# A change to a kernel

A Trainium2 kernel in raw Bass. Each change is traced through the code before it is run; then its result is given, and at the end why.

## The inputs

From the reference program:

~~~python
kernel_name = 'mk_dlrm_tower_d1_rec_r8_7b9e46'
~~~

The reference program's inputs, by name, type and shape:

~~~text
dense_ctx: float32 [512, 16]
ids: int32 [512, 32]
tbl_0: float32 [1000, 32]
tbl_1: float32 [12500, 32]
tbl_2: float32 [1000, 32]
tbl_3: float32 [12500, 32]
tbl_4: float32 [12500, 32]
tbl_5: float32 [1250, 32]
tbl_6: float32 [1250, 32]
tbl_7: float32 [12500, 32]
tbl_8: float32 [1000, 32]
tbl_9: float32 [12500, 32]
tbl_10: float32 [12500, 32]
tbl_11: float32 [125000, 32]
tbl_12: float32 [1250, 32]
tbl_13: float32 [12500, 32]
tbl_14: float32 [1250, 32]
tbl_15: float32 [125000, 32]
tbl_16: float32 [12500, 32]
tbl_17: float32 [1250, 32]
tbl_18: float32 [125000, 32]
tbl_19: float32 [12500, 32]
tbl_20: float32 [12500, 32]
tbl_21: float32 [1250, 32]
tbl_22: float32 [12500, 32]
tbl_23: float32 [12500, 32]
tbl_24: float32 [125000, 32]
tbl_25: float32 [12500, 32]
tbl_26: float32 [1000, 32]
tbl_27: float32 [125000, 32]
tbl_28: float32 [1000, 32]
tbl_29: float32 [1000, 32]
tbl_30: float32 [1250, 32]
tbl_31: float32 [125000, 32]
W_top1: float32 [272, 512]
b_top1: float32 [512]
W_top2: float32 [512, 256]
b_top2: float32 [256]
W_top3: float32 [256, 1]
L0_rec_filter_0: float32 [1, 1024, 128]
L0_rec_filter_1: float32 [1, 4096, 128]
~~~

## The kernel

This version passes the check below.

~~~python
from contextlib import ExitStack
import concourse.bass as bass
from concourse import mybir
F32 = mybir.dt.float32
F32R = mybir.dt.float32r
I32 = mybir.dt.int32
ALU = mybir.AluOpType
ACT = mybir.ActivationFunctionType
AXX = mybir.AxisListType.X
P = 128
B, F, D = 512, 32, 32
N1 = N2 = 128
DENSE = 16
H1, H2 = 512, 256
Q = P // F
TD = 4
COLS = TD * P
BLOCKS = B // P
PER_BLOCK = D // TD
NT = BLOCKS * PER_BLOCK
HG = COLS // N2
G = F // HG
WAYS = 2
ED = TD // WAYS
STEPS = G * WAYS
PER_STEP = HG * ED
UNITS = G * PER_STEP
J = 5
REST = ["vector", "vector", "vector", "vector", "vector"]
GATHER_TILES = 6
K1T = 3
STAGE = 9
X_T = 11
X_REP = 11
PRODUCT = [16, 18, 20, 22, 24]
Z1_HI = [17, 19, 21, 23, 25]
Z1_LO = [18, 20, 22, 24, 26]
LAYER1 = [20, 22, 24, 26, 28]
CUR1_HI = 27
CUR1_LO = 28
SUM1 = 30
SCALE = 29
SUM2_V = 2
SUM2_P = 6
BANKS = [(n - 0) % (2 * STEPS) % 3 for n in range(2 * STEPS)]
TERMS = 4
TERMS_AT = [n % TERMS for n in range(2 * (G - 1))]
def since(places, n):
    return next(k for k in range(1, len(places) + 1) if places[n - k] == places[n])
def rests(engine, tile, j):
    return REST.count(engine) * tile + REST[:j + 1].count(engine)
def live(tile):
    return not isinstance(tile, int) or 0 <= tile < NT
def due(n):
    return not isinstance(n, int) or n > 0
def tower(nc, a, tables, out):
    with ExitStack() as ctx:
        def sb(name, shape, dt=F32):
            return ctx.enter_context(nc.sbuf_tensor(name, shape, dt))
        def ps(name, shape=(P, COLS)):
            return ctx.enter_context(nc.psum_tensor(name, list(shape), F32))
        def sem(name):
            return ctx.enter_context(nc.semaphore(name))
        ids = sb("ids_sb", [P, BLOCKS, F], I32)
        next_ids = sb("next_ids", [P, F], I32)
        next_rows = sb("next_rows", [P, F, D])
        rows = sb("rows", [P, BLOCKS, F, D])
        ident = sb("ident_sb", [P, P])
        w1 = sb("w1", [P, J, N1])
        w1_back = sb("w1_back", [P, J, N1])
        w1_hi = sb("w1_hi", [P, J, N1], F32R)
        w1_lo = sb("w1_lo", [P, J - 1, N1], F32R)
        w2 = sb("w2", [P, G, COLS])
        w2_hi = sb("w2_hi", [P, G, COLS], F32R)
        w2_lo = sb("w2_lo", [P, G, COLS], F32R)
        dense = sb("dense_sb", [DENSE, B])
        bias1 = sb("bias1", [P, H1 // P])
        bias2 = sb("bias2", [P, H2 // P])
        w_top1 = sb("w_top1_sb", [P, K1T, H1])
        w_top2 = sb("w_top2_sb", [P, H1 // P, H2])
        w_top3 = sb("w_top3_sb", [P, H2 // P])
        staged = sb("staged", [P, TD, Q, F])
        x_rep = sb("x_rep", [P, COLS])
        rolled = sb("rolled", [P, J, COLS])
        z1 = sb("z1", [P, J, COLS])
        z1_hi = sb("z1_hi", [P, J, COLS], F32R)
        z1_lo = sb("z1_lo", [P, J, COLS], F32R)
        cur1_hi = sb("cur1_hi", [P, 2, COLS], F32R)
        cur1_lo = sb("cur1_lo", [P, 2, COLS], F32R)
        sum1 = sb("sum1", [P, BLOCKS, COLS])
        scale = sb("scale", [P, 2, F, TD])
        acc2_v = sb("acc2_v", [P, 2, ED, N2])
        terms = sb("terms", [P, TERMS, ED, HG, N2])
        acc4_p = sb("acc4_p", [P, 2, ED, HG, N2])
        acc2_p = sb("acc2_p", [P, 2, ED, N2])
        sum2_v = sb("sum2_v", [P, BLOCKS, ED, N2])
        sum2_p = sb("sum2_p", [P, BLOCKS, ED, N2])
        sums = sb("sums", [P, 2, B])
        hid1 = sb("hid1", [P, H1 // P, B])
        hid2 = sb("hid2", [P, H2 // P, B])
        y_row = sb("y_row", [1, B])
        mixed = [[ps(f"mixed{i}{c}") for c in range(ED)] for i in range(3)]
        x_t = ps("x_t")
        acc1 = ps("acc1")
        *banks_h1, h2_0, h2_1, bank_y = [x_t, *mixed[2], *mixed[0], *mixed[1]]
        banks_h2 = [h2_0, h2_1]
        s_ids = sem("s_ids")
        s_ident = sem("s_ident")
        s_w1_in = sem("s_w1_in")
        s_w2_in = sem("s_w2_in")
        s_top_in = sem("s_top_in")
        s_gather = sem("s_gather")
        s_out = sem("s_out")
        s_w2_hi = sem("s_w2_hi")
        s_w2_lo = sem("s_w2_lo")
        s_w1 = sem("s_w1")
        s_w1_hi = sem("s_w1_hi")
        s_w1_lo = sem("s_w1_lo")
        s_zeroed = sem("s_zeroed")
        s_next_ids = sem("s_next_ids")
        s_rows = sem("s_rows")
        s_staged = sem("s_staged")
        s_x_t = sem("s_x_t")
        s_x_rep = sem("s_x_rep")
        s_rolled = [sem(f"s_rolled{j}") for j in range(J)]
        s_scale = sem("s_scale")
        s_z1 = sem("s_z1")
        s_z1_hi = sem("s_z1_hi")
        s_z1_lo_v = sem("s_z1_lo_v")
        s_z1_lo_p = sem("s_z1_lo_p")
        s_l1 = sem("s_l1")
        s_cur1_hi = sem("s_cur1_hi")
        s_cur1_lo = sem("s_cur1_lo")
        s_sum1 = sem("s_sum1")
        s_mixed = sem("s_mixed")
        s_added_v = sem("s_added_v")
        s_terms = sem("s_terms")
        s_added_p = sem("s_added_p")
        s_last_terms = sem("s_last_terms")
        s_folded = sem("s_folded")
        s_sum2_v = sem("s_sum2_v")
        s_sum2_p = sem("s_sum2_p")
        s_sums1 = sem("s_sums1")
        s_turned = sem("s_turned")
        s_sums2 = sem("s_sums2")
        s_h1 = sem("s_h1")
        s_hid1 = sem("s_hid1")
        s_h2 = sem("s_h2")
        s_hid2 = sem("s_hid2")
        s_y = sem("s_y")
        s_y_row = sem("s_y_row")
        LAST = NT // 2 - 1
        T1 = STEPS
        def over_pairs(eng, pair_of_tiles):
            pair_of_tiles(-1)
            pair_of_tiles(0)
            with eng.Fori(1, LAST) as pair:
                pair_of_tiles(pair)
            pair_of_tiles(LAST)
        def layer1_work(pair, p, s, at):
            first = at < STEPS
            if at % STEPS != s or not live(2 * pair + p + (2 if first else 1)):
                return []
            if first:
                return [(2 * pair + p + 2, pair + 1, p)]
            return [(2 * pair + p + 1, pair + p, 1 - p)]
        def coordinates(pair, p):
            return (pair % (PER_BLOCK // 2)) * 2 * TD + p * TD
        def rows_of(pair, p):
            return rows[:, bass.ds(pair // (PER_BLOCK // 2), 1), :, bass.ds(coordinates(pair, p), TD)]
        def z1_lo_ready(eng, tile, j):
            engine = REST[j]
            eng.wait_ge({"vector": s_z1_lo_v, "pool": s_z1_lo_p}[engine], rests(engine, tile, j))
        def take_rest1(eng, tile, j):
            eng.wait_ge(s_z1_hi, J * tile + j + 1)
            dest, some = (z1_lo, slice(0, P)) if j < J - 1 else (z1_hi, slice(F, 2 * F))
            return eng.tensor_tensor(dest[some, j], z1[some, j], z1_hi[some, j].bitcast(F32),
                                     ALU.subtract)
        def add_relu(eng, total, src, pair):
            part = total[:, bass.ds(pair // (PER_BLOCK // 2), 1)]
            if len(part.shape) == 4:
                part = part.rearrange("p o d n -> p (o d) n")
            else:
                part = part.rearrange("p o c -> p (o c)")
            return eng.scalar_tensor_tensor(out=part, in0=src, scalar=0.0, in1=part,
                                            op0=ALU.max, op1=ALU.add)
        block = ctx.enter_context(nc.Block())
        @block.sync
        def _(sp):
            sp.dma_start(ids[:], a["ids"]).then_inc(s_ids, 16)
            sp.dma_start(ident[:], a["ident"]).then_inc(s_ident, 16)
            sp.dma_start(w1[:].rearrange("p j n -> p (j n)"), a["w1_forth"]).then_inc(s_w1_in, 16)
            sp.dma_start(w1_back[:].rearrange("p j n -> p (j n)"), a["w1_back"]).then_inc(
                s_w1_in, 16)
            sp.dma_start(w2[:], a["w2"]).then_inc(s_w2_in, 16)
            sp.dma_start(dense[:], a["dense"]).then_inc(s_top_in, 16)
            sp.dma_start(bias1[:], a["b_top1"]).then_inc(s_top_in, 16)
            sp.dma_start(bias2[:], a["b_top2"]).then_inc(s_top_in, 16)
            sp.dma_start(w_top3[:], a["w_top3"]).then_inc(s_top_in, 16)
            sp.dma_start(w_top1[:, 0:2], a["w_top1"][0:2 * P].rearrange("(k p) n -> p k n", p=P)
                         ).then_inc(s_top_in, 16)
            sp.dma_start(w_top1[0:DENSE, 2], a["w_top1"][2 * P:]).then_inc(s_top_in, 16)
            sp.dma_start(w_top2[:], a["w_top2"].rearrange("(k p) n -> p k n", p=P)).then_inc(
                s_top_in, 16)
            def shift(tile):
                sp.wait_ge(s_x_rep, tile + 1)
                for j in range(J - 1):
                    if due(tile):
                        sp.wait_ge(s_z1, J * (tile - 1) + j + 1)
                    for q in range(Q):
                        k = Q * j + q
                        sp.dma_start(rolled[F * q:F * (q + 1), j], x_rep[k:k + F]).then_inc(
                            s_rolled[j], 16)
                if due(tile):
                    sp.wait_ge(s_z1, J * tile)
                sp.dma_start(rolled[0:3 * F, J - 1], x_rep[F // 2:F // 2 + 3 * F]).then_inc(
                    s_rolled[J - 1], 16)
            shift(0)
            with sp.Fori(1, NT) as tile:
                shift(tile)
            sp.wait_ge(s_y_row, 1)
            sp.dma_start(out, y_row[:]).then_inc(s_out, 16)
            sp.wait_ge(s_out, 16)
        TOP_IN = 7 * 16
        @block.gpsimd
        def _(pool):
            def gather(dest, of_ids, fields):
                for f in fields:
                    nc.gpsimd.indirect_dma_start(
                        out=dest[:, f, :], out_offset=None, in_=tables[f],
                        in_offset=bass.IndirectOffsetOnAxis(ap=of_ids[:, f:f + 1], axis=0),
                    ).then_inc(s_gather, 16)
            def take_ids(t):
                nc.gpsimd.tensor_copy(
                    next_ids[:], ids[:, bass.ds(t, 1)].rearrange("p o f -> p (o f)")
                ).then_inc(s_next_ids, 1)
                pool.wait_ge(s_next_ids, t)
                pool.wait_ge(s_rows, t)
            def move_rows(t):
                pool.wait_ge(s_gather, 16 * F * (t + 1))
                nc.gpsimd.tensor_copy(rows[:, bass.ds(t, 1)].rearrange("p o f d -> p (o f) d"),
                                      next_rows[:]).then_inc(s_rows, 1)
            def add_terms(tile, par, g):
                step = G * tile + g
                pool.wait_ge(s_terms, step + 1)
                if g > 1:
                    pool.wait_ge(s_added_p, (G - 1) * tile + g - 1)
                nc.gpsimd.tensor_tensor(acc4_p[:, par], acc4_p[:, par], terms[:, TERMS_AT[(G - 1) * par + g - 1]],
                                        ALU.add).then_inc(s_added_p, 1)
            def fold(tile, par):
                pool.wait_ge(s_added_p, (G - 1) * (tile + 1))
                nc.gpsimd.tensor_tensor(acc4_p[:, par, :, 0:2], acc4_p[:, par, :, 0:2],
                                        acc4_p[:, par, :, 2:4], ALU.add).then_inc(s_folded, 1)
                pool.wait_ge(s_folded, 2 * tile + 1)
                if due(tile - 1):
                    pool.wait_ge(s_sum2_p, tile - 1)
                nc.gpsimd.tensor_tensor(acc2_p[:, par], acc4_p[:, par, :, 0],
                                        acc4_p[:, par, :, 1], ALU.add).then_inc(s_folded, 1)
            def tile_work(pair, p, gathers=()):
                tile = 2 * pair + p
                for s in range(STEPS):
                    for j in range(J):
                        for u, _, _ in layer1_work(pair, p, s, Z1_LO[j]):
                            if REST[j] == "pool":
                                take_rest1(nc.gpsimd, u, j).then_inc(s_z1_lo_p, 1)
                    is_last = isinstance(tile, int) and tile == NT - 1 and s == STEPS - 1
                    if live(tile) and s % WAYS == 1 and s > 1 and not is_last:
                        add_terms(tile, p, s // WAYS)
                    if s == 1 and live(tile - 1):
                        fold(tile - 1, 1 - p)
                    if s % WAYS == 1 and gathers:
                        gather(next_rows, next_ids, gathers[s // WAYS])
            pool.wait_ge(s_ids, 16)
            gather(rows[:, 0], ids[:, 0], range(F))
            pool.wait_ge(s_gather, 16 * F)
            pool.sem_inc(s_rows, 1)
            tile_work(-1, 1)
            def block_of_tiles(t):
                spots = GATHER_TILES * G
                take_ids(t + 1)
                for k in range(PER_BLOCK):
                    some = [range(F * n // spots, F * (n + 1) // spots)
                            for n in range(k * G, (k + 1) * G)] if k < GATHER_TILES else ()
                    if k == GATHER_TILES:
                        move_rows(t + 1)
                    tile_work(t * (PER_BLOCK // 2) + k // 2, k % 2, some)
            block_of_tiles(0)
            with pool.Fori(1, BLOCKS - 1) as t:
                block_of_tiles(t)
            first = (BLOCKS - 1) * PER_BLOCK // 2
            with pool.Fori(first, LAST) as pair:
                tile_work(pair, 0)
                tile_work(pair, 1)
            tile_work(LAST, 0)
            tile_work(LAST, 1)
        @block.scalar
        def _(act):
            act.wait_ge(s_w2_in, 16)
            for g in range(0, G, 2):
                nc.scalar.activation(w2_hi[:, g:g + 2], w2[:, g:g + 2], ACT.Copy).then_inc(
                    s_w2_hi, 1)
            act.wait_ge(s_w1, 1)
            nc.scalar.activation(w1_hi[:], w1[:], ACT.Copy).then_inc(s_w1_hi, 1)
            def stage(tile, pair, p):
                act.wait_ge(s_rows, pair // (PER_BLOCK // 2) + 1)
                if due(tile):
                    act.wait_ge(s_x_t, tile)
                src = rows_of(pair, p).rearrange("p o f d -> p d o f")
                nc.scalar.activation(staged[:], src.to_broadcast([P, TD, Q, F]),
                                     ACT.Copy).then_inc(s_staged, 1)
            def copy_scale(tile, pair, p):
                nc.scalar.activation(scale[:, p],
                                     rows_of(pair, p).rearrange("p o f d -> p (o f) d"),
                                     ACT.Copy).then_inc(s_scale, 1)
            def copy_x(tile):
                act.wait_ge(s_x_t, tile + 1)
                if due(tile):
                    act.wait_ge(s_z1, J * tile)
                nc.scalar.activation(x_rep[:], x_t[:], ACT.Copy).then_inc(s_x_rep, 1)
            def round_z1(tile, j):
                act.wait_ge(s_z1, J * tile + j + 1)
                nc.scalar.activation(z1_hi[:, j], z1[:, j], ACT.Copy).then_inc(s_z1_hi, 1)
            def relu_hi(tile, par):
                act.wait_ge(s_l1, J * (tile + 1))
                if due(tile - 1):
                    act.wait_ge(s_mixed, STEPS * (tile - 1))
                nc.scalar.activation(cur1_hi[:, par], acc1[:], ACT.Relu).then_inc(s_cur1_hi, 1)
            def make_terms(tile, par, s):
                g = s // WAYS
                act.wait_ge(s_mixed, STEPS * tile + s + 1)
                act.wait_ge(s_scale, tile + 1)
                if g == 0 and due(tile - 1):
                    act.wait_ge(s_folded, 2 * (tile - 1))
                if g > 0:
                    place = (G - 1) * par + g - 1
                    readers = (G - 1) * tile + g - since(TERMS_AT, place)
                    if due(readers):
                        act.wait_ge(s_added_p, readers)
                for c in range(ED):
                    for hh in range(HG):
                        h, d = HG * g + hh, ED * (s % WAYS) + c
                        dest = acc4_p[:, par] if g == 0 else terms[:, TERMS_AT[place]]
                        last = nc.scalar.activation(
                            dest[:, c, hh], mixed[BANKS[STEPS * par + s]][c][:, N2 * hh:N2 * (hh + 1)],
                            ACT.Copy, scale=scale[:, par, h, d:d + 1])
                last.then_inc(s_terms, 1)
            def pair_of_tiles(pair):
                for p in range(2):
                    for s in range(STEPS):
                        for tile, its_pair, par in layer1_work(pair, p, s, STAGE):
                            stage(tile, its_pair, par)
                        for tile, its_pair, par in layer1_work(pair, p, s, SCALE):
                            copy_scale(tile, its_pair, par)
                        for tile, _, _ in layer1_work(pair, p, s, X_REP):
                            copy_x(tile)
                        for j in range(J):
                            for tile, _, _ in layer1_work(pair, p, s, Z1_HI[j]):
                                round_z1(tile, j)
                        for tile, _, par in layer1_work(pair, p, s, CUR1_HI):
                            relu_hi(tile, par)
                        if live(2 * pair + p) and s % WAYS == 1:
                            make_terms(2 * pair + p, p, s)
            over_pairs(act, pair_of_tiles)
            act.wait_ge(s_turned, 1)
            nc.scalar.activation(sums[:, 1], acc1[:], ACT.Copy).then_inc(s_sums2, 1)
            act.wait_ge(s_top_in, TOP_IN)
            for m in range(H1 // P):
                act.wait_ge(s_h1, m + 1)
                nc.scalar.activation(hid1[:, m], banks_h1[m][:], ACT.Relu,
                                     bias=bias1[:, m:m + 1]).then_inc(s_hid1, 1)
            for m in range(H2 // P):
                act.wait_ge(s_h2, m + 1)
                nc.scalar.activation(hid2[:, m], banks_h2[m][:], ACT.Relu,
                                     bias=bias2[:, m:m + 1]).then_inc(s_hid2, 1)
        @block.vector
        def _(dve):
            for total in (sum1, sum2_v, sum2_p):
                nc.vector.memset(total[:], 0.0).then_inc(s_zeroed, 1)
            nc.vector.memset(rolled[3 * F:, J - 1], 0.0).then_inc(s_zeroed, 1)
            dve.wait_ge(s_w1_in, 32)
            nc.vector.tensor_tensor(w1[:], w1[:], w1_back[:], ALU.add).then_inc(s_w1, 1)
            for n, g in enumerate(range(0, G, 2)):
                dve.wait_ge(s_w2_hi, n + 1)
                nc.vector.tensor_tensor(w2_lo[:, g:g + 2], w2[:, g:g + 2],
                                        w2_hi[:, g:g + 2].bitcast(F32), ALU.subtract).then_inc(
                                            s_w2_lo, 1)
            dve.wait_ge(s_w1_hi, 1)
            nc.vector.tensor_tensor(w1_lo[:], w1[:, 0:J - 1], w1_hi[:, 0:J - 1].bitcast(F32),
                                    ALU.subtract).then_inc(s_w1_lo, 1)
            nc.vector.tensor_tensor(w1_hi[2 * F:3 * F, J - 1], w1[2 * F:3 * F, J - 1],
                                    w1_hi[2 * F:3 * F, J - 1].bitcast(F32),
                                    ALU.subtract).then_inc(s_w1_lo, 1)
            dve.wait_ge(s_zeroed, 4)
            def product1(tile, j):
                dve.wait_ge(s_rolled[j], 16 * (Q if j < J - 1 else 1) * (tile + 1))
                if due(tile):
                    dve.wait_ge(s_l1, J * (tile - 1) + j + 1)
                nc.vector.tensor_tensor(z1[:, j], rolled[:, j], x_rep[:], ALU.mult).then_inc(
                    s_z1, 1)
            def relu_lo(tile, par):
                dve.wait_ge(s_cur1_hi, tile + 1)
                nc.vector.scalar_tensor_tensor(
                    out=cur1_lo[:, par], in0=acc1[:], scalar=0.0, in1=cur1_hi[:, par].bitcast(F32),
                    op0=ALU.max, op1=ALU.subtract).then_inc(s_cur1_lo, 1)
            def sum_relu1(tile, pair):
                if due(tile):
                    dve.wait_ge(s_sum1, tile)
                dve.wait_ge(s_cur1_hi, tile + 1)
                add_relu(nc.vector, sum1, acc1[:], pair).then_inc(s_sum1, 1)
            def add_step(tile, par, s):
                g, way = divmod(s, WAYS)
                dve.wait_ge(s_mixed, STEPS * tile + s + 1)
                if g == 0:
                    dve.wait_ge(s_scale, tile + 1)
                    if due(tile - 1):
                        dve.wait_ge(s_sum2_v, tile - 1)
                banks = mixed[BANKS[STEPS * par + s]]
                for hh in range(HG):
                    for c in range(ED):
                        h, d = HG * g + hh, ED * way + c
                        src, total = banks[c][:, N2 * hh:N2 * (hh + 1)], acc2_v[:, par, c]
                        x_h = scale[:, par, h, d:d + 1]
                        if h == 0:
                            nc.vector.tensor_scalar(total, src, x_h, None, ALU.mult).then_inc(
                                s_added_v, 1)
                            continue
                        dve.wait_ge(s_added_v, UNITS * tile + ED * h + c - ED + 1)
                        nc.vector.scalar_tensor_tensor(
                            out=total, in0=src, scalar=x_h, in1=total, op0=ALU.mult,
                            op1=ALU.add).then_inc(s_added_v, 1)
            def sum_relu2_v(tile, pair, par):
                dve.wait_ge(s_added_v, UNITS * (tile + 1))
                if due(tile):
                    dve.wait_ge(s_sum2_v, tile)
                add_relu(nc.vector, sum2_v, acc2_v[:, par], pair).then_inc(s_sum2_v, 1)
            def last_terms(par):
                four = acc4_p[:, par]
                dve.wait_ge(s_terms, G * NT)
                dve.wait_ge(s_added_p, (G - 1) * NT - 1)
                nc.vector.tensor_tensor(four, four, terms[:, TERMS_AT[(G - 1) * par + G - 2]],
                                        ALU.add).then_inc(s_last_terms, 1)
                dve.wait_ge(s_last_terms, 1)
                nc.vector.tensor_tensor(four[:, :, 0:2], four[:, :, 0:2], four[:, :, 2:4],
                                        ALU.add).then_inc(s_last_terms, 1)
                dve.wait_ge(s_last_terms, 2)
                nc.vector.tensor_tensor(acc2_p[:, par], four[:, :, 0], four[:, :, 1],
                                        ALU.add).then_inc(s_last_terms, 1)
                dve.wait_ge(s_last_terms, 3)
            def sum_relu2_p(tile, pair, par):
                if not isinstance(tile, int) or tile < NT - 1:
                    dve.wait_ge(s_folded, 2 * (tile + 1))
                if due(tile):
                    dve.wait_ge(s_sum2_p, tile)
                add_relu(nc.vector, sum2_p, acc2_p[:, par], pair).then_inc(s_sum2_p, 1)
            def pair_of_tiles(pair):
                for p in range(2):
                    tile = 2 * pair + p
                    for s in range(STEPS):
                        if s == SUM2_V and live(tile - 1):
                            sum_relu2_v(tile - 1, pair - 1 + p, 1 - p)
                        if s == SUM2_P and live(tile - 1):
                            sum_relu2_p(tile - 1, pair - 1 + p, 1 - p)
                        for j in range(J):
                            for u, _, _ in layer1_work(pair, p, s, Z1_LO[j]):
                                if REST[j] == "vector":
                                    take_rest1(nc.vector, u, j).then_inc(s_z1_lo_v, 1)
                            for u, _, _ in layer1_work(pair, p, s, PRODUCT[j]):
                                product1(u, j)
                        for u, _, par in layer1_work(pair, p, s, CUR1_LO):
                            relu_lo(u, par)
                        for u, its_pair, _ in layer1_work(pair, p, s, SUM1):
                            sum_relu1(u, its_pair)
                        if live(tile) and s % WAYS == 0:
                            add_step(tile, p, s)
                        if isinstance(tile, int) and tile == NT - 1 and s == 1:
                            dve.wait_ge(s_sum1, NT)
                            nc.vector.tensor_reduce(
                                out=sums[:, 0].rearrange("p (t b) -> p t b", t=BLOCKS),
                                in_=sum1[:].rearrange("p t (d b) -> p t b d", d=TD), op=ALU.add,
                                axis=AXX).then_inc(s_sums1, 1)
            over_pairs(dve, pair_of_tiles)
            sum_relu2_v(NT - 1, LAST, (NT - 1) % 2)
            last_terms((NT - 1) % 2)
            sum_relu2_p(NT - 1, LAST, (NT - 1) % 2)
            dve.wait_ge(s_y, 1)
            nc.vector.tensor_copy(y_row[:], bank_y[0:1, :]).then_inc(s_y_row, 1)
        @block.tensor
        def _(pe):
            pe.wait_ge(s_ident, 16)
            pe.wait_ge(s_w1_lo, 2)
            pe.wait_ge(s_w2_lo, G // 2)
            def transposes(tile):
                pe.wait_ge(s_staged, tile + 1)
                if due(tile):
                    pe.wait_ge(s_x_rep, tile)
                for d in range(TD):
                    last = nc.tensor.transpose(x_t[:, P * d:P * (d + 1)],
                                               staged[:, d].rearrange("p q f -> p (q f)"), ident[:])
                last.then_inc(s_x_t, 1)
            def layer1(tile, j):
                z1_lo_ready(pe, tile, j)
                if j == 0 and due(tile):
                    pe.wait_ge(s_sum1, tile)
                if j == J - 1:
                    nc.tensor.matmul(acc1[:], w1_hi[:, j], z1_hi[:, j], start=False,
                                     stop=True).then_inc(s_l1, 1)
                    return
                nc.tensor.matmul(acc1[:], w1_hi[:, j], z1_hi[:, j], start=j == 0, stop=False)
                nc.tensor.matmul(acc1[:], w1_lo[:, j], z1_hi[:, j], start=False, stop=False)
                nc.tensor.matmul(acc1[:], w1_hi[:, j], z1_lo[:, j], start=False,
                                 stop=False).then_inc(s_l1, 1)
            def mix(tile, par, s):
                g, way = divmod(s, WAYS)
                if s == 0:
                    pe.wait_ge(s_cur1_lo, tile + 1)
                g_back, way_back = divmod(s - since(BANKS, STEPS * par + s), WAYS)
                if way_back == 0 and due(UNITS * tile + PER_STEP * (g_back + 1)):
                    pe.wait_ge(s_added_v, UNITS * tile + PER_STEP * (g_back + 1))
                if way_back == 1 and due(G * tile + g_back + 1):
                    pe.wait_ge(s_terms, G * tile + g_back + 1)
                for c in range(ED):
                    bank = mixed[BANKS[STEPS * par + s]][c]
                    d = ED * way + c
                    hi, lo = (x[:, par, P * d:P * (d + 1)] for x in (cur1_hi, cur1_lo))
                    nc.tensor.matmul(bank[:], hi, w2_hi[:, g], start=True, stop=False)
                    nc.tensor.matmul(bank[:], hi, w2_lo[:, g], start=False, stop=False)
                    last = nc.tensor.matmul(bank[:], lo, w2_hi[:, g], start=False, stop=True)
                last.then_inc(s_mixed, 1)
            def pair_of_tiles(pair):
                for p in range(2):
                    tile = 2 * pair + p
                    for s in range(STEPS):
                        for u, _, _ in layer1_work(pair, p, s, X_T):
                            transposes(u)
                        for j in range(J):
                            for u, _, _ in layer1_work(pair, p, s, LAYER1[j]):
                                layer1(u, j)
                        if live(tile):
                            mix(tile, p, s)
            over_pairs(pe, pair_of_tiles)
            def turn(t):
                tiles = PER_BLOCK * (t + 1)
                pe.wait_ge(s_sum2_v, tiles)
                pe.wait_ge(s_sum2_p, tiles)
                for n, (part, c) in enumerate((part, c) for part in (sum2_v, sum2_p)
                                              for c in range(ED)):
                    last = nc.tensor.matmul(acc1[:, P * t:P * (t + 1)], part[:, t, c], ident[:],
                                            start=n == 0, stop=n == 2 * ED - 1)
                return last
            pe.wait_ge(s_sum1, NT)
            for t in range(BLOCKS - 1):
                turn(t)
            pe.wait_ge(s_top_in, TOP_IN)
            pe.wait_ge(s_sums1, 1)
            for m in range(H1 // P):
                if m == 1:
                    pe.wait_ge(s_terms, G * NT - 1)
                if m == 3:
                    pe.wait_ge(s_added_v, UNITS * NT)
                cut = slice(m * P, (m + 1) * P)
                nc.tensor.matmul(banks_h1[m][:], w_top1[:, 0, cut], sums[:, 0], start=True,
                                 stop=False)
                nc.tensor.matmul(banks_h1[m][:], w_top1[0:DENSE, 2, cut], dense[:], start=False,
                                 stop=False)
            turn(BLOCKS - 1).then_inc(s_turned, 1)
            pe.wait_ge(s_sums2, 1)
            for m in range(H1 // P):
                nc.tensor.matmul(banks_h1[m][:], w_top1[:, 1, m * P:(m + 1) * P], sums[:, 1],
                                 start=False, stop=True).then_inc(s_h1, 1)
            for k in range(H1 // P):
                pe.wait_ge(s_hid1, k + 1)
                for m in range(H2 // P):
                    last = nc.tensor.matmul(banks_h2[m][:], w_top2[:, k, m * P:(m + 1) * P],
                                            hid1[:, k], start=(k == 0), stop=(k == H1 // P - 1))
                    if k == H1 // P - 1:
                        last.then_inc(s_h2, 1)
            for k in range(H2 // P):
                pe.wait_ge(s_hid2, k + 1)
                last = nc.tensor.matmul(bank_y[0:1, :], w_top3[:, k:k + 1], hid2[:, k],
                                        start=(k == 0), stop=(k == H2 // P - 1))
            last.then_inc(s_y, 1)
def layer1_rows():
    import numpy as np
    forth, back = -np.ones((P, J), np.int64), -np.ones((P, J), np.int64)
    for p in range(P):
        q, i = divmod(p, F)
        for j in range(J):
            k = Q * j + q if j < J - 1 else F // 2
            if j == J - 1 and (q == 3 or i >= F // 2):
                continue
            m = (i + k) % F
            forth[p, j] = i * F + m
            if k:
                back[p, j] = m * F + i
    return forth, back
def kernel(**inputs):
    import numpy as np
    import concourse.bacc as bacc
    from concourse.bass_utils import run_bass_kernel_spmd
    def laid(x):
        return np.ascontiguousarray(x)
    f0 = np.asarray(inputs["L0_rec_filter_0"])[0]
    f1 = np.asarray(inputs["L0_rec_filter_1"])[0]
    with_none = np.concatenate([f0, np.zeros((1, N1), f0.dtype)])
    forth, back = layer1_rows()
    arrays = {
        "ids": laid(np.asarray(inputs["ids"]).reshape(BLOCKS, P, F).transpose(1, 0, 2)),
        "ident": np.eye(P, dtype=np.float32),
        "w1_forth": laid(with_none[forth].reshape(P, J * N1)),
        "w1_back": laid(with_none[back].reshape(P, J * N1)),
        "w2": laid(f1.reshape(F, N1, N2).transpose(1, 0, 2).reshape(P, G, COLS)),
        "dense": laid(np.asarray(inputs["dense_ctx"]).T),
        "b_top1": laid(np.asarray(inputs["b_top1"]).reshape(H1 // P, P).T),
        "b_top2": laid(np.asarray(inputs["b_top2"]).reshape(H2 // P, P).T),
        "w_top1": laid(inputs["W_top1"]),
        "w_top2": laid(inputs["W_top2"]),
        "w_top3": laid(np.asarray(inputs["W_top3"]).reshape(H2 // P, P).T),
    }
    for f in range(F):
        arrays[f"tbl_{f}"] = laid(inputs[f"tbl_{f}"])
    nc = bacc.Bacc("TRN2", target_bir_lowering=False, num_devices=1)
    aps = {k: nc.dram_tensor(f"in_{k}", x.shape, mybir.dt.from_np(x.dtype), kind="ExternalInput").ap()
           for k, x in arrays.items()}
    out = nc.dram_tensor("out_y", (1, B), F32, kind="ExternalOutput").ap()
    tower(nc, aps, [aps[f"tbl_{f}"] for f in range(F)], out)
    r = run_bass_kernel_spmd(nc, [{f"in_{k}": x for k, x in arrays.items()}], core_ids=[0])
    return r.results[0]["out_y"].reshape(B, 1)
~~~

## The check

Each version is built for the chip and then run in the instruction-level simulator with its race detector on. The run must end, and the outputs must be finite and agree with the reference within bounds. A version can fail by a data race, a semaphore race, a deadlock, NaN or inf, wrong values, a read of memory that it has not written, or a refusal by the build. The simulator fills memory that was never written with NaN and refuses most reads of bytes that still belong to an earlier tile. The race detector takes semaphore waits and drains, with what follows from them, as order. Queue order serves between TensorE's matmuls and transposes, except in the row-tile case below; on another engine it does not order a compute instruction's write after an earlier compute instruction's read, whatever the distance. It also counts as data races, when nothing orders them, two engines on one PSUM bank and 32-partition quadrant, reads included; two matmuls from different row tiles of one tiling mode into one bank and quadrant; and two Pool instructions in which different Q7 cores both read or both write the same 16 partitions, the cores being counted from each operand's start partition. A wait on an engine's compute instruction covers its earlier compute instructions. Most reads of SBUF or PSUM bytes last written under another tensor's name are refused, padding included.

## Change 1, to the kernel above

~~~diff
--- before.py
+++ after.py
@@ -17,6 +17,7 @@
 COLS = TD * P
 BLOCKS = B // P
 PER_BLOCK = D // TD
+PAIRS = PER_BLOCK // 2
 NT = BLOCKS * PER_BLOCK
 HG = COLS // N2
 G = F // HG
@@ -26,18 +27,19 @@
 PER_STEP = HG * ED
 UNITS = G * PER_STEP
 J = 5
-REST = ["vector", "vector", "vector", "vector", "vector"]
-GATHER_TILES = 6
+REST = ["vector", "pool", "vector", "pool", "vector"]
+EARLY = 26
+GATHER_TILES = 8
 K1T = 3
 STAGE = 9
 X_T = 11
 X_REP = 11
-PRODUCT = [16, 18, 20, 22, 24]
-Z1_HI = [17, 19, 21, 23, 25]
-Z1_LO = [18, 20, 22, 24, 26]
-LAYER1 = [20, 22, 24, 26, 28]
-CUR1_HI = 27
-CUR1_LO = 28
+PRODUCT = [14, 16, 18, 20, 22]
+Z1_HI = [15, 17, 19, 21, 23]
+Z1_LO = [20, 17, 24, 21, 26]
+LAYER1 = [22, 22, 26, 26, 28]
+CUR1_HI = 29
+CUR1_LO = 30
 SUM1 = 30
 SCALE = 29
 SUM2_V = 2
@@ -165,9 +167,9 @@
                 return [(2 * pair + p + 2, pair + 1, p)]
             return [(2 * pair + p + 1, pair + p, 1 - p)]
         def coordinates(pair, p):
-            return (pair % (PER_BLOCK // 2)) * 2 * TD + p * TD
+            return (pair % PAIRS) * 2 * TD + p * TD
         def rows_of(pair, p):
-            return rows[:, bass.ds(pair // (PER_BLOCK // 2), 1), :, bass.ds(coordinates(pair, p), TD)]
+            return rows[:, bass.ds(pair // PAIRS, 1), :, bass.ds(coordinates(pair, p), TD)]
         def z1_lo_ready(eng, tile, j):
             engine = REST[j]
             eng.wait_ge({"vector": s_z1_lo_v, "pool": s_z1_lo_p}[engine], rests(engine, tile, j))
@@ -177,7 +179,7 @@
             return eng.tensor_tensor(dest[some, j], z1[some, j], z1_hi[some, j].bitcast(F32),
                                      ALU.subtract)
         def add_relu(eng, total, src, pair):
-            part = total[:, bass.ds(pair // (PER_BLOCK // 2), 1)]
+            part = total[:, bass.ds(pair // PAIRS, 1)]
             if len(part.shape) == 4:
                 part = part.rearrange("p o d n -> p (o d) n")
             else:
@@ -230,6 +232,8 @@
                         out=dest[:, f, :], out_offset=None, in_=tables[f],
                         in_offset=bass.IndirectOffsetOnAxis(ap=of_ids[:, f:f + 1], axis=0),
                     ).then_inc(s_gather, 16)
+            def spots(fields, n):
+                return [fields[len(fields) * k // n:len(fields) * (k + 1) // n] for k in range(n)]
             def take_ids(t):
                 nc.gpsimd.tensor_copy(
                     next_ids[:], ids[:, bass.ds(t, 1)].rearrange("p o f -> p (o f)")
@@ -256,7 +260,7 @@
                     pool.wait_ge(s_sum2_p, tile - 1)
                 nc.gpsimd.tensor_tensor(acc2_p[:, par], acc4_p[:, par, :, 0],
                                         acc4_p[:, par, :, 1], ALU.add).then_inc(s_folded, 1)
-            def tile_work(pair, p, gathers=()):
+            def tile_work(pair, p, gathers=(), t=None):
                 tile = 2 * pair + p
                 for s in range(STEPS):
                     for j in range(J):
@@ -269,25 +273,30 @@
                     if s == 1 and live(tile - 1):
                         fold(tile - 1, 1 - p)
                     if s % WAYS == 1 and gathers:
-                        gather(next_rows, next_ids, gathers[s // WAYS])
+                        if t is None:
+                            gather(next_rows, next_ids, gathers[s // WAYS])
+                        else:
+                            gather(rows[:, t], ids[:, t], gathers[s // WAYS])
             pool.wait_ge(s_ids, 16)
             gather(rows[:, 0], ids[:, 0], range(F))
             pool.wait_ge(s_gather, 16 * F)
             pool.sem_inc(s_rows, 1)
+            gather(rows[:, 1], ids[:, 1], range(EARLY))
             tile_work(-1, 1)
-            def block_of_tiles(t):
-                spots = GATHER_TILES * G
+            tile_work(0, 0, spots(range(EARLY, F), G), 1)
+            pool.wait_ge(s_gather, 16 * F * 2)
+            pool.sem_inc(s_rows, 1)
+            tile_work(0, 1)
+            with pool.Fori(1, PAIRS - 1) as pair:
+                tile_work(pair, 0)
+                tile_work(pair, 1)
+            with pool.Fori(1, BLOCKS - 1) as t:
                 take_ids(t + 1)
+                some = spots(range(F), GATHER_TILES * G)
                 for k in range(PER_BLOCK):
-                    some = [range(F * n // spots, F * (n + 1) // spots)
-                            for n in range(k * G, (k + 1) * G)] if k < GATHER_TILES else ()
-                    if k == GATHER_TILES:
-                        move_rows(t + 1)
-                    tile_work(t * (PER_BLOCK // 2) + k // 2, k % 2, some)
-            block_of_tiles(0)
-            with pool.Fori(1, BLOCKS - 1) as t:
-                block_of_tiles(t)
-            first = (BLOCKS - 1) * PER_BLOCK // 2
+                    tile_work(t * PAIRS - 1 + k // 2, k % 2, some[k * G:(k + 1) * G])
+                move_rows(t + 1)
+            first = (BLOCKS - 1) * PAIRS - 1
             with pool.Fori(first, LAST) as pair:
                 tile_work(pair, 0)
                 tile_work(pair, 1)
@@ -302,7 +311,7 @@
             act.wait_ge(s_w1, 1)
             nc.scalar.activation(w1_hi[:], w1[:], ACT.Copy).then_inc(s_w1_hi, 1)
             def stage(tile, pair, p):
-                act.wait_ge(s_rows, pair // (PER_BLOCK // 2) + 1)
+                act.wait_ge(s_rows, pair // PAIRS + 1)
                 if due(tile):
                     act.wait_ge(s_x_t, tile)
                 src = rows_of(pair, p).rearrange("p o f d -> p d o f")
~~~

### Trace

1. The diff, hunk by hunk.
- Constants: `PAIRS` = 4. `REST` puts j=1 and j=3 on "pool". `EARLY` = 26, `GATHER_TILES` = 8. `PRODUCT`, `Z1_HI`, `Z1_LO`, `LAYER1`, `CUR1_HI`, `CUR1_LO` move. These touch z1, z1_hi, z1_lo, acc1, cur1_hi, cur1_lo, `s_z1_lo_p`, `s_z1_lo_v`, `s_l1`.
- `coordinates`, `rows_of`, `add_relu`, `stage`: `PER_BLOCK // 2` is renamed to `PAIRS`, same value 4.
- Pool: new helper `spots`. `tile_work` gets `t`, which selects rows/ids as the gather target in place of next_rows/next_ids.
- Pool driver: rows[:, 1] is gathered directly; `block_of_tiles(0)` is gone; the loop `Fori(1, BLOCKS - 1)` is written out with tiles offset by one pair; `first` is one less. It touches `s_gather`, `s_rows`, `s_next_ids`, next_ids, next_rows.

2. Sizes: COLS = 512, BLOCKS = 4, PER_BLOCK = 8, NT = 32, HG = 4, G = 8, STEPS = 16, ED = 2, LAST = 15. A place `at` below 16 lies in step `at` of tile u-2; one of 16 or more lies in step `at`-16 of tile u-1.

3. Remainders on Pool: do the counts agree with the waits? `rests("pool", u, 1)` = 2u+1 and j=3 gives 2u+2; vector gives 3u+1, 3u+2, 3u+3 for j = 0, 2, 4. Pool issues j=1 at step 1 and j=3 at step 5; the vector queue issues j=0, 2, 4 at steps 4, 8, 10. For u=0 Pool does this in `tile_work(-1, 1)`; for u=31 in `tile_work(LAST, 0)`. Counts agree.

4. Can Pool overwrite z1_lo[:, 1] while TensorE still reads tile u-1's? `take_rest1` waits `s_z1_hi` at 5u+2; the scalar engine got there after `s_z1` 5u+2; `product1(u, 1)` waited `s_l1` at 5(u-1)+2, which is `layer1(u-1, 1)` complete. LAYER1 = [22, 22, 26, 26, 28] keeps the order j=0..4, so the count names the right matmul. In the other direction, the next product into z1 waits for that `s_l1`, and `layer1` waits `s_z1_lo_p`, so Pool's read of z1 is over. Both directions close. The operands are all in SBUF, so the Trainium skill's ban on PSUM for GpSimd is not touched, and every operand starts at partition 0, so each Q7 core stays on its own 16 partitions.

5. Does the new schedule make a queue cycle? `product1(u, 0)` is at DVE step 14 of tile u-2; x_rep is copied at ACT step 11, after transposes at PE step 11. `copy_x(u)` waits `s_z1` 5u, and the last product of u-1 is at DVE step 6 of the same tile. `round_z1(u, 0)` at ACT step 15 needs the DVE step 14 product. Pool step 1 needs z1_hi j=1 at ACT step 1, from a product at DVE step 0. Pool step 5 needs ACT step 5, from DVE step 4. PE step 6 needs vector j=0 from step 4 and Pool j=1 from step 1; PE step 10 needs vector step 8 and Pool step 5; PE step 12 needs vector step 10. All needs point backwards or to an earlier queue position.

6. acc1 after the shift: `relu_hi` at ACT step 13 follows `layer1(u, 4)` at PE step 12; `relu_lo` and `sum_relu1` at DVE step 14 wait `s_cur1_hi`, so the two readers do not share the bank at once. The next group's `layer1(u+1, 0)` waits `s_sum1` u+1, which covers the earlier `relu_lo` on that queue. `mix` at s=0 of tile u waits `s_cur1_lo` u+1. The cur1 slots are guarded by `pe`'s mixes through `s_mixed` 16(u-1). Closed.

7. Direct gather of block 1. The first 32 gathers bring `s_gather` to 512, waited for in full. Then 26 early ones, and `spots(range(26, 32), 8)` splits the last 6 over the eight odd steps of `tile_work(0, 0, ...)`. Total 64 gathers, 1024, and `pool.wait_ge(s_gather, 16 * F * 2)` is exactly that. Then `sem_inc` brings `s_rows` to 2. Bytes of rows[:, 1] are disjoint from rows[:, 0] and are first read after `s_rows` 2. Closed.

8. Tile coverage on Pool: tiles -1, 0, 1; `Fori(1, 3)` gives pairs 1 and 2, tiles 2 to 5; t=1 gives pairs 3 to 6; t=2 gives pairs 7 to 10; `first` = 3·4-1 = 11, so pairs 11 to 14, then 15. Every tile once, in order.

9. Loop over t, first trip, t=1: `take_ids(t + 1)` is `take_ids(2)`. The body is unchanged: a tensor_copy with `.then_inc(s_next_ids, 1)`, then `pool.wait_ge(s_next_ids, t)` with t=2, then `pool.wait_ge(s_rows, t)`. What is `s_next_ids` by then? Its only increment in the kernel is that tensor_copy. Formerly `block_of_tiles(0)` called `take_ids(1)` first, giving 1, so that the call for 2 made it 2. That call left with the removed block, and the new block-1 path does not increment `s_next_ids`: it uses `ids[:, t]` directly and raises `s_gather` and `s_rows`.

10. So after the first copy the count is 1 and Pool waits for 2. Could another engine supply the missing increment? None names `s_next_ids`. Could the second trip? It lies behind the wait on the same queue. Pool stands there for ever, before `tile_work` of tile 6.

11. What follows: the remainder j=1 of tile 7 is never made, so `layer1(7, 1)` waits on `s_z1_lo_p` at 15 while Pool has issued only tiles 0 to 6 (14 increments). TensorE stops, then the others; `s_y` never arrives and the output DMA is never issued. No schedule avoids it.

12. The remaining counts: `s_rows` is 2 at the first trip, so that second wait alone would pass. `move_rows(2)` wants 1536 and three blocks of gathers give 1536. `s_gather` and `s_rows` were carried over correctly; only `s_next_ids` was not.

13. Weighing: the z1_lo, acc1 and row-gather changes are ordered by the waits named, and nothing in tiles 0 to 5 shows a race. The certain fault is the `s_next_ids` wait for 2 after a single increment, met on the first trip of the t loop. The forecast is a hang.

Verdict before the run: it deadlocks (chance of passing: 3 in 100).

### Result

The version deadlocked.

~~~text
DeadlockException: Deadlock detected!
simulate(): machine quiescent with 12 timeline(s) still parked — deadlock:
  Core 0: PL waits for an instruction of its own.
  The program has branches, so an instruction said to be still to come may never run.
  Core 0: PL is stuck at I-556 (EventSemaphore, just before kernel.py:179): s_next_ids (Sem113) is 1 and must be >= 2. PL I-546 (TensorCopy, kernel.py:238) adds 1 on each pass of its loop, and PL is stuck in that loop at I-556.
  Core 0: DVE is stuck at I-2822 (EventSemaphore, just before kernel.py:187): s_folded (Sem137) is 10 and must be >= 12. PL I-574 (TensorTensor, kernel.py:256) would add 1, but comes 4 instructions after I-556, where PL is stuck; 23 more instructions would add to it.
  Core 0: SP is stuck at I-4724 (FusedRegOps, just before kernel.py:214): s_x_rep (Sem117) is 8 and must be >= 9. ACT I-1853 (Activation, kernel.py:328) adds 1 on each pass of its loop, and ACT is stuck in that loop at I-1791; 1 more instruction would add to it.
  Core 0: ACT is stuck at I-1791 (Activation, kernel.py:331): s_z1 (Sem124) is 39 and must be >= 40. DVE I-2680 (TensorTensor, kernel.py:
~~~

## Trying a fix

Steps 9 and 10 found this fault: PL at I-556 sees `s_next_ids` at 1 and needs 2, in `take_ids(2)`. The repair must count from block 2, whose copy is now first; the other parked queues in the cut message likely follow.

~~~diff
--- before.py
+++ after.py
@@ -239,5 +239,5 @@
                     next_ids[:], ids[:, bass.ds(t, 1)].rearrange("p o f -> p (o f)")
                 ).then_inc(s_next_ids, 1)
-                pool.wait_ge(s_next_ids, t)
+                pool.wait_ge(s_next_ids, t - 1)
                 pool.wait_ge(s_rows, t)
             def move_rows(t):
~~~

The two calls, for blocks 2 and 3, now wait for counts 1 and 2, each reached by the copy just before it, so the gathers still read finished ids. `s_rows` stands at 2 and 3 there, and `move_rows` wants 1536 and 2048, both supplied. The risk is a race in later tiles that the hang hid; the remainder split repeats the orders of tiles 0 to 5, so a pass is expected. Chance of passing: 88 in 100.

The patched version passed the check.

The patched version passed, so the run confirms the count and shows that the deadlock hid no second fault that the check finds; it was not run on a chip. The patch cures the fault: each wait still requires the copy just issued. It adds no order and gives up no part of the change. The printed code shows no other threshold to mend. No run tested the remainder split or the direct gather alone.

## Why change 1 failed

A wait above the sum of the increments that can come before it never ends; the rule follows from the code. Before the change, `block_of_tiles(0)` made the copy for block 1, so the copies made equalled the argument of `take_ids`. A chip would hang too (not run): the Trainium skill's page "Debugging Trainium Hangs" names unsatisfiable semaphore waits as a usual cause.

The trace in hindsight. The forecast of a hang was right. Steps 9 and 10 decided it: one increment, a wait for 2, and no other source.

Step 11 is false in "TensorE stops, then the others". The message shows DVE parked directly on Pool's `s_folded`: `sum_relu2_p` for tile 5 needs the fold that Pool would make in tile 6. ACT in turn lacks DVE's fortieth product, which `round_z1` needs for tile 7. The count of 14 against 15 in that step is right, and TensorE likely parks there as well, but the printed message is cut off before any line for it.

The patched version keeps the schedule, remainder split and direct gather of steps 3 to 8 and passes, so the check found no fault in what those steps closed.

To carry over. When the first trip of a loop is peeled off and rewritten, list each semaphore that the removed call incremented, and recount every wait on each of them, on whatever queue it stands; a threshold that comes from the loop index is easily missed.
